# A change to a kernel

A Trainium2 kernel in raw Bass. Each change is traced through the code before it is run; then its result is given, and at the end why.

## The inputs

From the reference program:

~~~python
kernel_name = 'mk_macaron_d1_jaxref_r4_7b093c'
~~~

The reference program's inputs, by name, type and shape:

~~~text
L0_attn_hidden_states: float32 [4, 2048, 256]
L0_attn_Wq: float32 [256, 256]
L0_attn_Wk: float32 [256, 256]
L0_attn_Wv: float32 [256, 256]
L0_attn_Wo: float32 [256, 256]
L0_attn_W1: float32 [256, 128]
L0_attn_b1: float32 [128]
L0_attn_W2: float32 [128, 256]
L0_attn_b2: float32 [256]
L0_ffn_router_w: float32 [16, 256]
L0_ffn_router_bias: float32 [16]
L0_ffn_up_proj: float32 [16, 256, 128]
L0_ffn_gate_proj: float32 [16, 256, 128]
L0_ffn_down_proj: float32 [16, 128, 256]
L0_ffn_sh_gate: float32 [256, 256]
L0_ffn_sh_up: float32 [256, 256]
L0_ffn_sh_down: float32 [256, 256]
~~~

## The kernel

This version passes the check below. Parts that the changes do not touch are left out, as marked.

~~~python
from contextlib import ExitStack
import concourse.bass as bass
from concourse import mybir
F32 = mybir.dt.float32
F32R = mybir.dt.float32r
BF16 = mybir.dt.bfloat16
I32 = mybir.dt.int32
U32 = mybir.dt.uint32
U16 = mybir.dt.uint16
ALU = mybir.AluOpType
ACT = mybir.ActivationFunctionType
AX = mybir.AxisListType
ds = bass.ds
P = 128
B, S, D = 4, 2048, 256
KC = D // P
NE = 16
# ... lines 18 to 21 left out
PARTS = {0: ((0, 1), (2, 3)), 1: ((0, 1), (2,), (3,))}
def part_of(layer, b):
    return next(n for n, p in enumerate(PARTS[layer]) if b in p)
def part_pairs(batches):
    return (len(batches) * 2 * S // P + NE) // 2
EA = max(sum(part_pairs(p) for p in parts) for parts in PARTS.values())
# ... lines 28 to 31 left out
LARGEST = [max(part_pairs(parts[n]) for parts in PARTS.values() if n < len(parts)) for n in range(3)]
# ... lines 33 to 42 left out
NS = 4
class Signal:
    def __init__(self, sem, per=1, head=4):
        self.sem, self.per, self.head = sem, per, head
    def done(self, g, k=None):
        return (g + self.head) * self.per + (self.per if k is None else k)
    def freed(self, g, n):
        return (g - n + self.head + 1) * self.per
def steps(eng, n, todo, spans=None, end=None, head=None, between=None, tail=None):
    last = max(lag for lag, _ in todo)
    head = head or (last + NS - 1) // NS * NS
    loops = (n - head) // NS
    def turn(i, r, inside):
        for lag, step in todo:
            if inside or 0 <= i - lag < n:
                step(i - lag, (r - lag) % NS)
    for i in range(head):
        turn(i, i % NS, False)
        if between:
            between(i)
    first = head
    for bodies, extra, enter in spans or [(loops, None, None)]:
        if enter:
            enter()
        if not bodies:
            continue
        with eng.Fori(0, bodies) as j:
            for r in range(NS):
                turn(j * NS + (first + r), r, True)
            if extra:
                extra(j)
        first += bodies * NS
    if end:
        end()
    for i in range(first, n + last):
        turn(i, i % NS, False)
        if tail:
            tail(i - n)
def macaron_kernel(nc, x_in, wq, wk, wv, wo, w1, b1, w2, b2, rw_t, rbias, up, gate, down,
                   shg_t, shu_t, shd_t, out, plan):
    ctx = ExitStack()
    with ctx:
        def sb(name, shape, dt=F32):
            return ctx.enter_context(nc.sbuf_tensor(name, shape, dt))
        def signal(name, per=1, head=4):
            return Signal(ctx.enter_context(nc.semaphore(name)), per, head)
# ... lines 89 to 92 left out
        ys = [nc.dram_tensor(f"slot_results{i}", [2 * n * P, D], F32).ap() for i, n in enumerate(LARGEST)]
# ... lines 94 to 97 left out
        ys_v = [a.rearrange("(g t p) d -> g p t d", t=2, p=P) for a in ys]
        down_low_d = nc.dram_tensor("expert_down_low_parts", [P, NE * D], F32).ap()
# ... lines 100 to 102 left out
        down_raw = over("expert_down_raw", [P, NE, D], shared_at)
        ed_l = over("expert_down_low", [P, NE, D], shared_at, F32R)
# ... lines 105 to 140 left out
        rows, outs = ring[:, 0:NS], ring[:, NS:2 * NS]
# ... lines 142 to 161 left out
        def exps_of(n):
            s_ = n % SELF_SLOTS
            return pt_packed[:, s_ * 3 * P:(s_ + 1) * 3 * P] if s_ < 5 else \
                flat((work[:, 0], outs[:, NS - 1])[s_ - 5])[:, 0:3 * P]
# ... lines 166 to 224 left out
        table = sb("experts_of_four_pairs", [1, EA // 4], I32)
# ... lines 226 to 228 left out
        raw_split = signal("raw_split", 2, 4)
# ... lines 230 to 232 left out
        phase_done = {e: signal(f"phase_done_{e}", 1, 0) for e in ("pe", "act", "dve")}
# ... lines 234 to 236 left out
        outs_stored = [signal(f"results_stored{i}", 16, 0) for i in range(NS)]
# ... lines 238 to 256 left out
        table_ready = signal("expert_table_ready", 1, 0)
# ... lines 258 to 268 left out
        e_tr = signal("slot_rows_transposed")
# ... lines 270 to 277 left out
        down_in = [signal(f"expert_down_in{i}", 16, 0) for i in range(2)]
        down_split = signal("expert_down_split", 2, 0)
        down_kept = signal("expert_down_low_kept", 16, 0)
        down_back = signal("expert_down_low_back", 16, 0)
        e_dn = signal("expert_down_multiplied")
        e_out = signal("expert_rows_ready")
# ... lines 284 to 324 left out
        count = {"T": 0, "E": 0, "C": 0, "R": 0, "A": 0}
        all_pairs = 0
        phases = []
        groups = combined = tables = starts = 0
        stored_of = {}
        for n, (kind, layer, b, last) in enumerate(plan):
            ph = {"kind": kind, "layer": layer, "b": b, "n": n, "ring": all_pairs}
            ph["ln"] = count["T"] + count["A"]
            ph["e_before"] = count["E"]
            ph["tokens_before"] = count["R"]
            ph["combined"] = combined
            if kind == "E":
                ph.update(e=count["E"], r=n, parts=[])
                for part in b:
                    batches = PARTS[layer][part]
                    first = sum(part_pairs(p) for p in PARTS[layer][:part])
                    ph["parts"].append({"n": part, "batches": batches, "pairs": part_pairs(batches), "first": first,
                                        "table": sum(len(PARTS[q]) for q in range(layer)) + part + 1,
                                        "lists": sum(len(PARTS[q]) for q in range(layer)) + part + 1,
                                        "normed": layer * B + batches[-1] + 1})
                    all_pairs += part_pairs(batches)
                    count["E"] += part_pairs(batches)
                    for q in batches:
                        stored_of[layer, q] = all_pairs
                ph["pairs"] = sum(p["pairs"] for p in ph["parts"])
                ph["first"] = ph["parts"][0]["first"]
            else:
                part = part_of(layer, b)
                ph.update(par=b % 2, r=count["R"], start=PARTS[layer][part][0] == b, end=PARTS[layer][part][-1] == b,
                          first=sum(part_pairs(p) for p in PARTS[layer][:part]), table=tables, part=part)
            if kind == "T":
# ... lines 356 to 360 left out
                tables += ph["end"]
            elif kind == "A":
# ... lines 363 to 366 left out
            elif kind == "C":
# ... lines 368 to 372 left out
            ph["chained"] = bool(kind == "T" and n and phases[-1]["kind"] == "T")
            ph["joined"] = bool(kind == "T" and n and phases[-1]["kind"] == "A")
            groups += {"T": 3 if ph["chained"] or ph["joined"] else 2, "A": PB // 2 + 1}.get(kind, 0)
            phases.append(ph)
        for ph in phases:
            after = phases[ph["n"] + 1] if ph["n"] + 1 < len(phases) else {"kind": ""}
            ph["opens"] = after if after["kind"] == "A" or after["kind"] == "T" and after["joined"] else None
            ph["next"] = phases[ph["n"] + 1] if ph["kind"] == "T" and phases[ph["n"] + 1]["kind"] == "T" else None
            ph["hosts"] = None
            before = [q for q in phases[:ph["n"]] if q["layer"] == ph["layer"] and q["kind"] in "TE"]
            if ph["kind"] == "T" and before and before[-1]["kind"] == "T":
                ph["hosts"] = before[-1]
            if ph["kind"] == "E" and before[-1]["b"] not in ph["parts"][0]["batches"]:
                ph["hosts"] = before[-1]
        for ph in phases:
            before = phases[ph["n"] - 1] if ph["n"] else {"chained": False}
            ph["late"] = before["hosts"] if ph["kind"] == "E" and before["chained"] else None
            ph["begun"] = HOSTED_LATE if ph["late"] else HOSTED if ph["hosts"] else NS
        def inverse_width(ph):
            return 2 * part_pairs(range(PARTS[ph["layer"]][ph["part"]].index(ph["b"]) + 1))
        def fence(eng, me, n):
            for other in phase_done:
                if other != me and n:
                    eng.wait_ge(phase_done[other].sem, n)
# ... lines 397 to 399 left out
        def ln_group(ph, i):
            return ph["ln_groups"] + next(n for n, (a, b) in enumerate(groups_of(ph)) if a <= i < b)
        def table_late(ph):
            return phases[ph["n"] - 1]["hosts"] is not None
        def last_of(ph, n):
            return ph["last"][n] if isinstance(n, int) else (ph["last"][0][0], n)
# ... lines 406 to 415 left out
        def _(sp):
            for m, w in enumerate((shg_t, shu_t)):
# ... lines 418 to 428 left out
            def load_rows(ph, i, s):
                sp.wait_ge(c_out.sem, c_out.freed(ph["c"] + i, NS))
                sp.dma_start(rows[:, s], acc_v[ph["b"] * PB + i]).then_inc(rows_in[s].sem, 16)
            def store_rows(ph, i, s):
                sp.wait_ge(a_out.sem, a_out.done(ph["a"] + i))
                sp.dma_start(acc_v[ph["b"] * PB + i], outs[:, s]).then_inc(outs_stored[s].sem, 16)
            def load_sum(ph, n):
                (b, i), l = last_of(ph, n), ph["combined"] + n
                if n == 0:
                    if ph["kind"] == "T":
                        sp.wait_ge(a_out.sem, a_out.done(phases[ph["n"] - 1]["a"] + 3))
                    else:
                        for s in range(NS):
                            sp.wait_ge(norm_stored[s].sem, 32 * ph["tokens_before"])
                if l >= 2 and (n >= 2 or ph["kind"] != "T"):
                    sp.wait_ge(sums_stored[n % 2].sem, 8 * (l - n % 2))
                sp.dma_start(last_rows_of(ph, n), acc_v[b * PB + i]).then_inc(sums_in[n % 2].sem, 16)
            def store_sum(ph, n):
# ... lines 447 to 452 stand in the diff
                    if n + 2 < len(ph["last"]):
                        load_sum(ph, n + 2)
            def next_tokens(ph):
                sp.wait_ge(c_out.sem, c_out.done(ph["c"] + PB - 1))
                for s in range(NS):
                    sp.wait_ge(outs_stored[s].sem, used(ph, s, s))
                load_tokens(phases[ph["n"] + 1], range(NS))
            def load_tokens(ph, pairs):
                src, first = acc_v if ph["layer"] else x_v, ph["b"] * PB
                for i in pairs:
                    sp.dma_start(ring[:, i], src[first + i]).then_inc(token_in[i].sem, 16)
            def tokens(ph):
                before = phases[ph["n"] - 1]["kind"] if ph["n"] else ""
                after = phases[ph["n"] + 1]
                if ph["joined"]:
                    for i in range(NS, PB):
                        sp.wait_ge(outs_stored[i - NS].sem, used(phases[ph["n"] - 1], i, i - NS))
                        load_tokens(ph, [i])
                else:
                    load_tokens(ph, range({"": 0, "T": PB}.get(before, NS), PB))
                def load_when_stored(i):
                    sp.wait_ge(token_stored[i].sem, 16 * (ph["r"] + 1))
                    load_tokens(after, [i])
                for i in range(PB):
                    if ph["n"] == 0:
                        for e in range(i * NE // PB, (i + 1) * NE // PB):
                            load_expert(e)
                    sp.wait_ge(ln_rows.sem, ln_rows.done(ph["ln"] + i))
# ... lines 481 to 495 stand in the diff
                        load_when_stored(i - 1)
                    if ph["opens"] and 2 <= i < 2 + NS:
                        sp.wait_ge(token_stored[i - 2].sem, 16 * (ph["r"] + 1))
                        load_rows(after, i - 2, i - 2)
                if after["kind"] == "T":
                    load_when_stored(PB - 1)
                if ph["n"] == 0:
# ... lines 503 to 510 stand in the diff
                for m, w in enumerate((gate, up)):
                    sp.dma_start(raw[:, k % 4, :, m * EH:(m + 1) * EH],
                                 w[e].rearrange("(k p) h -> p k h", p=P)).then_inc(raw_in[k % 4].sem, 16)
            for ph in phases:
# ... lines 515 to 524 stand in the diff
                if ph["chained"] or ph["joined"]:
                    tokens(ph)
                    continue
                if ph["n"]:
                    for other in phase_done:
                        sp.wait_ge(phase_done[other].sem, ph["n"])
                for s in range(NS):
                    sp.wait_ge(outs_stored[s].sem, ph["ring"] * (16 // NS))
                for sig in token_stored:
                    sp.wait_ge(sig.sem, 16 * ph["tokens_before"])
                if ph["kind"] == "T":
                    tokens(ph)
                elif ph["kind"] == "A":
                    if ph["last"]:
                        load_sum(ph, 0)
                        load_sum(ph, 1)
                    for i in range(NS, PB):
                        load_rows(ph, i, i % NS)
                    for i in range(PB - 1):
                        if ph["last"]:
                            exchange_sums(ph, LAST_ADDED[i])
                        if i:
                            store_rows(ph, i - 1, (i - 1) % NS)
                        if i == PB - 2 and ph["opens"]["last"]:
                            load_sum(ph["opens"], 0)
                            load_sum(ph["opens"], 1)
                        if i == NS:
# ... lines 552 to 560 stand in the diff
                    exchange_sums(ph, range(PB))
                elif ph["kind"] == "C":
                    for i in range(PB):
                        sp.dma_start(ring[:, i], acc_v[ph["b"] * PB + i]).then_inc(token_in[i].sem, 16)
                    for i in range(PB):
                        sp.wait_ge(c_out.sem, c_out.done(ph["c"] + i))
                        sp.dma_start(out_v[ph["b"] * PB + i], ring[:, i]).then_inc(token_stored[i].sem, 16)
            for s in range(NS):
                sp.wait_ge(outs_stored[s].sem, all_pairs * (16 // NS))
            for sig in token_stored:
                sp.wait_ge(sig.sem, 16 * (count["R"] + 1))
        @block.gpsimd
        def _(gp):
            def made(ins):
                ins.then_inc(gp_step.sem, 1)
                made.n += 1
                gp.wait_ge(gp_step.sem, made.n)
            made.n = 0
            gp.sem_inc(raw_split.sem, raw_split.head * raw_split.per)
# ... lines 580 to 628 left out
            for k in range(NE + 3):
                e = k - 2
                gp.wait_ge(raw_in[k % 4].sem, 16 * sum(loads[k % 4:k + 1:4]))
                hi, lo = (sg_h[:, k], sg_l[:, k]) if k < 2 else (eg_h[:, e], eg_l[:, e]) if e < NE else (wq_h[:], wq_l[:])
                gp.tensor_copy(hi, raw[:, k % 4]).then_inc(raw_split.sem, 1)
                gp.wait_ge(raw_split.sem, raw_split.done(k, 1))
                gp.tensor_tensor(lo, raw[:, k % 4], hi.bitcast(F32), ALU.subtract).then_inc(raw_split.sem, 1)
            for k in range(DOWN_PARTS):
                n = (k + DOWN_PARTS // 2) % DOWN_PARTS
                part = slice(n * NE // DOWN_PARTS, (n + 1) * NE // DOWN_PARTS)
                gp.wait_ge(down_in[2 * n // DOWN_PARTS].sem, 16)
                gp.tensor_copy(ed_h[:, part], down_raw[:, part]).then_inc(down_split.sem, 1)
                gp.wait_ge(down_split.sem, 2 * k + 1)
                gp.tensor_tensor(ed_l[:, part], down_raw[:, part], ed_h[:, part].bitcast(F32), ALU.subtract)\
                    .then_inc(down_split.sem, 1)
            def results_stored(layer, b):
                for s in range(NS):
                    gp.wait_ge(outs_stored[s].sem, stored_of[layer, b] * (16 // NS))
            def gather_pair(into, sig, layer, b, i):
                part = part_of(layer, b)
                for t in range(2):
                    for k in range(2):
                        gp.indirect_dma_start(
                            into[:, t, k, :], None, ys[part],
                            bass.IndirectOffsetOnAxis(ap=slot[:, b, k, 2 * i + t:2 * i + t + 1], axis=0))\
                            .then_inc(sig.sem, 16)
            def last_pair(ph, n):
                (b, i), l = last_of(ph, n), ph["combined"] + n
                if n == 0:
                    results_stored(1, b)
                    if ph["kind"] == "T":
                        gp.wait_ge(c_out.sem, c_out.done(phases[ph["n"] - 1]["c"] + PB - 1))
                    else:
                        gp.wait_ge(phase_done["pe"].sem, ph["n"])
# ... lines 663 to 677 left out
            def gather_all(ph):
                results_stored(1, ph["b"])
                gp.wait_ge(phase_done["pe"].sem, ph["n"])
                for i in range(PB):
                    for t in range(2):
                        for k in range(2):
                            gp.indirect_dma_start(
                                final_rows[:, i, t, k, :], None, ys[ph["part"]],
                                bass.IndirectOffsetOnAxis(ap=slot[:, ph["b"], k, 2 * i + t:2 * i + t + 1], axis=0))\
                                .then_inc(finals_in[i].sem, 16)
            def slot_rows(ph):
                first = 0
                begin = ph["pairs"] - 2 * PB + NS
                for part in ph["parts"]:
                    gp.wait_ge(list_ready.sem, part["lists"])
                    for s in range(NS):
                        gp.wait_ge(norm_stored[s].sem, 32 * part["normed"])
                    for i in range(first, first + part["pairs"]):
                        if i < NS:
                            gp.wait_ge(token_stored[i].sem, 16 * ph["tokens_before"])
                        gp.wait_ge(e_tr.sem, e_tr.freed(ph["e"] + i, NS))
                        for t in range(2):
                            page = 2 * (ph["first"] + i) + t
                            gp.indirect_dma_start(rows[:, i % NS, t, :], None, norm_d[0:(part["batches"][-1] + 1) * S],
# ... lines 702 to 705 left out
                    first += part["pairs"]
                if ph["last"]:
                    for n in range((ph["pairs"] - begin) // 2, PB):
# ... lines 709 to 717 left out
            for ph in phases:
                if ph["opens"] and ph["kind"] != "A":
                    if ph["kind"] == "E":
                        slot_rows(ph)
                    gather(ph["opens"], 0, 2)
                if ph["kind"] == "T" and ph["hosts"]:
                    gp.wait_ge(placed.sem, ph["hosts"]["r"] + 1)
                    for n in range(INVERSE if ph["next"] or not ph["chained"] else BEGUN_LATE):
                        build(ph["hosts"], n)
                elif ph["kind"] == "T" and ph["last"]:
                    for n in range(len(ph["last"])):
                        last_pair(ph, n)
                elif ph["kind"] == "E" and not ph["opens"]:
                    slot_rows(ph)
                elif ph["kind"] == "A":
                    gather(ph, 2, PB)
                elif ph["kind"] == "C":
# ... lines 735 to 738 left out
        def _(act):
            for sig in (ln_rows, tr_high, gu_tanh, e_high, e_tanh, e_hth, e_out, a_high, a_qh, a_mt, x_exp, s_xf, s_kh, s_va,
                        s_hc, s_cm, s_ckh, s_vc, s_exp):
                act.sem_inc(sig.sem, sig.head * sig.per)
# ... lines 743 to 748 left out
                act.wait_ge(norm_stored[i % NS].sem, 16 * (2 * ph["r"] + i // NS))
                apply_norm(ph, i, ring[:, i], xn[:, i % NS])
            def token_high(ph, i):
                g, k = ph["t"] + i, i % 2
                act.wait_ge(tr_pe.sem, tr_pe.done(g))
                act.wait_ge(gu_pe.sem, gu_pe.freed(g, 2))
                act.activation(flat(xt_h[:, k]), bank[k][:], ACT.Copy)\
                    .then_inc(tr_high.sem, 1)
            def attention_high(ph, i):
                act.wait_ge(a_tr.sem, a_tr.done(ph["a"] + i))
                act.activation(flat(xt_h[:, 0]), bank[0][:], ACT.Copy).then_inc(a_high.sem, 1)
            def first_high(ph):
                attention_high(ph, 0)
                act.activation(flat(xf), bank[0][:], ACT.Copy).then_inc(s_xf.sem, 1)
            def attention_apply(ph, i):
# ... lines 764 to 769 stand in the diff
                    g = ph["t"] + i
                    for h in range(SH // P):
                        act.wait_ge(gu_pe.sem, gu_pe.done(g, h + 1))
                        act.activation(th[:, h], bank[2 + h][:, 0:2 * P], ACT.Silu).then_inc(gu_tanh.sem, 1)
                if not ph["chained"] and not ph["joined"]:
                    apply(ph, 0)
                    apply(ph, 1)
                for i in range(PB + 1):
                    if i < PB and not (i == 0 and ph["chained"] or i < 2 and ph["joined"]):
                        high(ph, i)
                    if i == PB and ph["next"]:
                        high(ph["next"], 0)
                    if i:
# ... lines 783 to 788 stand in the diff
                    act.wait_ge(dn_pe.sem, dn_pe.done(ph["t"] + PB - 2))
                    attention_apply(ph["opens"], 0)
                    first_high(ph["opens"])
                act.drain().then_inc(phase_done["act"].sem, 1)
                act.wait_ge(route.sem, ph["route"] + ROUTE_D)
                act.activation(wexp[:, 1, :], wexp[:, 0, :], ACT.Exp).then_inc(route_act.sem, 1)
# ... lines 795 to 800 stand in the diff
                    act.wait_ge(e_gu.sem, e_gu.freed(g, 2))
                    act.activation(flat(xt_h[:, k]), bank[k][:], ACT.Copy)\
                        .then_inc(e_high.sem, 1)
                def tanh(i, s):
                    g, k = ph["e"] + i, s % 2
                    act.wait_ge(e_gu.sem, e_gu.done(g))
                    act.wait_ge(e_hid.sem, e_hid.freed(g, 2))
                    act.activation(th[:, k].rearrange("p (t n) -> p t n", t=2),
                                   bank[2 + k][:].rearrange("p (t m n) -> p t m n", t=2, m=2)[:, :, 0, :],
                                   ACT.Silu).then_inc(e_tanh.sem, 1)
                def result(i, s):
                    g = ph["e"] + i
                    act.wait_ge(e_dn.sem, e_dn.done(g))
                    act.wait_ge(outs_stored[s].sem, used(ph, i, s) - 16)
                    act.activation(flat(outs[:, s]), bank[6 + s % 2][:], ACT.Copy)\
                        .then_inc(e_out.sem, 1)
                def turned_high(i, s):
# ... lines 818 to 821 left out
                into, before = [None], 0
                def store(i, s):
                    part, start = into[0]
                    act.wait_ge(e_out.sem, e_out.done(ph["e"] + i))
                    act.dma_start(ys_v[part["n"]][ds(i - start, 1)].rearrange("a p t d -> p (a t) d"), outs[:, s])\
                        .then_inc(outs_stored[s].sem, 16)
                def part_begins(part, start):
                    def enter():
                        into[0] = part, start
                    return enter
                spans = []
                for part in ph["parts"]:
                    before += part["pairs"]
                    spans.append((part["pairs"] // NS - (before == ph["pairs"]), None,
                                  part_begins(part, before - part["pairs"])))
                def tail(i):
# ... lines 838 to 844 stand in the diff
                b = ph["a"] // PB
                def apply(i):
                    if i < PB:
                        attention_apply(ph, i)
                def high(i):
                    attention_high(ph, i)
                def queries_high(i):
                    a = ph["a"] + i
                    act.wait_ge(a_q.sem, a_q.done(a))
                    act.activation(flat(q_h[:, i % 2]), bank[1][:], ACT.Copy).then_inc(a_qh.sem, 2)
                def maxima(i):
                    a = ph["a"] + i
                    act.wait_ge(a_mtr.sem, a_mtr.done(a))
                    act.activation(mt[:], bank[0][:, 0:2 * P], ACT.Copy).then_inc(a_mt.sem, 1)
                def exps(i):
# ... lines 860 to 898 left out
                def self_exps():
                    for n in range(H):
                        act.wait_ge(s_st.sem, s_st.done(b, n + 1))
                        if n == SELF_SLOTS - 1:
                            act.wait_ge(token_stored[PB - 1].sem, 16 * ph["tokens_before"])
                            act.wait_ge(outs_stored[NS - 1].sem, ph["ring"] * (16 // NS))
# ... lines 905 to 908 left out
                        if n == 3:
                            high(1)
# ... lines 911 to 916 left out
                high(2)
                apply(3)
                for i in range(1, PB):
# ... lines 920 to 932 left out
                    if i + 2 < PB:
                        high(i + 2)
                    apply(i + 3)
            for ph in phases:
                if not ph["chained"]:
                    fence(act, "act", ph["n"])
                {"T": tokens, "E": experts, "C": lambda ph: None, "A": attention}[ph["kind"]](ph)
                if ph["kind"] != "T":
                    act.drain().then_inc(phase_done["act"].sem, 1)
        @block.vector
        def _(dve):
            for sig in (ln_stats, ln_small, tr_low, logits_dve, chosen, last_out, gu_hid, t_out, e_low, e_hid, e_ht, c_out, a_low,
                        a_ql, a_den, a_norm, a_out, x_mx, s_kl, s_hm, s_ckl, s_mx):
                dve.sem_inc(sig.sem, sig.head * sig.per)
# ... lines 947 to 975 left out
            def tokens(ph):
# ... lines 977 to 1009 left out
                hosted = route_slots(ph["hosts"], bank[1 if ph["chained"] else 5]) if ph["hosts"] else None
                listed_late = phases[ph["n"] - 1]["hosts"] if ph["chained"] else None
# ... lines 1012 to 1072 left out
                if not ph["next"]:
                    if hosted and not ph["chained"]:
                        list_slots(ph["hosts"])
                    weight_differences()
                dve.drain().then_inc(phase_done["dve"].sem, 1)
# ... lines 1078 to 1080 left out
            def layer_norm(ph, i):
# ... lines 1082 to 1102 left out
                for _ in range(NEWTON):
# ... lines 1104 to 1218 left out
            def list_slots(ph):
# ... lines 1220 to 1222 left out
                if ph["end"]:
                    dve.wait_ge(words_pe.sem, ph["table"] + 1)
# ... lines 1225 to 1228 left out
                if ph["end"]:
                    pairs, first = part_pairs(PARTS[ph["layer"]][ph["part"]]), ph["first"]
                    dve.wait_ge(list_step.sem, list_step.done(r, 3))
                    dve.tensor_copy(listed[:, 2 * first:2 * (first + pairs)], listed_f[:, 0:2 * pairs])                        .then_inc(list_ready.sem, 1)
                    dve.tensor_copy(table[:, first // 4:(first + pairs) // 4].bitcast(U16),
                                    bank[5][0:1, WORDS:WORDS + pairs // 2]).then_inc(table_ready.sem, 1)
            def experts(ph):
# ... lines 1236 to 1256 left out
                host, between = ph["hosts"], None
                hosted = route_slots(host, bank[5]) if host else None
                if host and ph["combined"]:
                    for sig in sums_stored:
                        dve.wait_ge(sig.sem, 8 * ph["combined"])
                def between(i):
                    if ph["late"]:
                        for n in range(BEGUN_LATE + 3 * i, min(BEGUN_LATE + 3 * i + 3, INVERSE)):
                            build(ph["late"], n)
                        if i == LATE - 1:
                            list_slots(ph["late"])
                        i -= LATE
                    if 0 <= i < ROUTE_CHUNKS:
                        next(hosted)
                    for n in range(3 * (i - ROUTE_CHUNKS), 3 * (i - ROUTE_CHUNKS) + 3):
                        if 0 <= n < INVERSE:
                            build(host, n)
                    if i == LISTED_AT:
                        list_slots(host)
                begun = ph["begun"]
                summed = PB // 2 if ph["last"] else 0
                def tail(i):
                    if ph["opens"] and -2 <= i <= 0:
                        attention_head(ph["opens"], i + 2)
                bodies = (ph["pairs"] - begun) // NS - summed - (ph["opens"] is not None)
                spans = [(bodies, None, None), (summed, sum_two, None)]
                steps(dve, ph["pairs"], [(0, low), (1, hidden), (2, turned)], spans=spans, head=begun,
                      between=between if host else None, tail=tail)
# ... lines 1285 to 1289 left out
            def add_results(results, sig, b, i, g, src, dst):
                for t in range(2):
                    dve.scalar_tensor_tensor(src(t), results[:, t, 0, :],
                                             wts[:, b, 0, ds(2 * i + t, 1)], src(t),
                                             ALU.mult, ALU.add).then_inc(sig.sem, 1)
                for t in range(2):
                    dve.wait_ge(sig.sem, sig.done(g, 1 + t))
                    dve.scalar_tensor_tensor(dst(t), results[:, t, 1, :],
                                             wts[:, b, 1, ds(2 * i + t, 1)], src(t),
# ... lines 1299 to 1311 left out
            def attention(ph):
# ... lines 1313 to 1346 left out
                def add(i):
                    a, s = ph["a"] + i, i % NS
                    dve.wait_ge(a_wo.sem, a_wo.done(a))
                    dve.wait_ge(outs_stored[s].sem, used(ph, i, s) - 16)
                    dve.tensor_tensor(flat(outs[:, s]), output_bank(ph, i)[:], flat(xa(i)[:]), ALU.add)\
# ... lines 1352 to 1424 left out
            for ph in phases:
                if not ph["chained"]:
                    fence(dve, "dve", ph["n"])
                {"T": tokens, "E": experts, "C": combine, "A": attention}[ph["kind"]](ph)
                if ph["kind"] != "T":
                    dve.drain().then_inc(phase_done["dve"].sem, 1)
        @block.tensor
        def _(pe):
            for sig in (inverted, tr_pe, logits_pe, gu_pe, dn_pe, e_tr, e_gu, e_htr, e_dn, a_tr, a_q, a_mtr,
                        a_wo, x_sm, x_st, x_pv, s_kv, s_h, s_cp, s_ckv, s_sm, s_st, s_pv):
                pe.sem_inc(sig.sem, sig.head * sig.per)
# ... lines 1436 to 1444 left out
            def keep_busy(into, n):
                for _ in range(n):
                    pe.matmul(into[:].rearrange("p (a k) -> p a k", k=P), ones_b[:],
                              mask_q[:].unsqueeze(1).broadcast_to([P, 4, P]), start=True, stop=True)
            def three(out_, lh, ll, rh, rl, first, last):
                pe.matmul(out_, lh, rh, start=first, stop=False)
# ... lines 1451 to 1457 left out
            def invert(ph, a, b):
# ... lines 1459 to 1463 left out
                if b == INVERSE and ph["end"]:
# ... lines 1465 to 1467 left out
            def token_turn(ph, i):
# ... lines 1469 to 1471 left out
                if i == 3 and ph["chained"]:
                    r = ph["hosts"]
                    pe.wait_ge(route.sem, r["route"] + ROUTE_PICKED + ROUTE_RESET_FIRST * r["start"] + 2)
                turn_pair(lambda t, c: xn[:, i % NS, t, c * P:(c + 1) * P], k, tr_pe.sem)
            def token_gate_up(ph, i):
                g, k = ph["t"] + i, i % 2
                pe.wait_ge(tr_low.sem, tr_low.done(g))
                if isinstance(i, int) and i == 0:
                    pe.wait_ge(raw_split.sem, raw_split.done(1))
# ... lines 1481 to 1498 left out
            def tokens(ph):
                turn = token_turn
                def down_(i, s):
# ... lines 1502 to 1509 left out
                listed_late = phases[ph["n"] - 1]["hosts"] if ph["chained"] else None
                inverted_by = INVERTED_CHAINED if ph["chained"] else INVERTED_BY
                for i in range(PB + 2):
                    if i < PB and not (i == 0 and ph["chained"] or i < 2 and ph["joined"]):
                        turn(ph, i)
                    if i == PB and ph["next"]:
                        turn(ph["next"], 0)
                    if i == 2 and ph["chained"]:
                        pe.wait_ge(tr_low.sem, tr_low.done(ph["t"] + 1))
                        ranks(ph["hosts"], bank[1])
                    if 1 <= i <= PB and not (i == 1 and ph["joined"]):
                        token_gate_up(ph, i - 1)
                    if i >= 2:
                        down_(i - 2, (i - 2) % NS)
                    if i == PB + 1 and ph["opens"]:
                        keep_busy(bank[2], 9)
                        rows_turned(ph["opens"], 0)
                        keep_busy(bank[2], 5)
                        queries(ph["opens"], 0)
                    if listed_late and i < 4:
                        invert(listed_late, INVERTED_LATE[i], INVERTED_LATE[i + 1])
                    if ph["hosts"]:
                        if i == 1 and not ph["chained"]:
                            ranks(ph["hosts"], bank[5])
                        if i >= 4:
                            invert(ph["hosts"], inverted_by[i - 4], inverted_by[i - 3])
                pe.drain().then_inc(phase_done["pe"].sem, 1)
            def experts(ph):
                keep_busy(bank[2], 16 if table_late(ph) else 4)
                pe.wait_ge(table_ready.sem, ph["parts"][0]["table"])
                if ph["layer"] == 0:
                    pe.wait_ge(raw_split.sem, raw_split.done(NE + 1))
# ... lines 1542 to 1561 stand in the diff
                    pe.wait_ge(e_low.sem, e_low.freed(g, 2))
                    turn_pair(lambda t, c: rows[:, s, t, c * P:(c + 1) * P], k, e_tr.sem)
                def gate_up(i, s):
# ... lines 1565 to 1571 stand in the diff
                            m = three(bank[2 + k][:, t * 2 * EH:(t + 1) * 2 * EH],
                                      xt_h[:, k, c, t * P:(t + 1) * P], xt_l[:, k, c, t * P:(t + 1) * P],
                                      wh[:, c, :], wl[:, c, :], c == 0, c == KC - 1)
                    m.then_inc(e_gu.sem, 1)
                def turn_hidden(i, s):
                    g, k = ph["e"] + i, s % 2
                    pe.wait_ge(e_hid.sem, e_hid.done(g))
                    pe.wait_ge(e_ht.sem, e_ht.freed(g, 1))
                    for t in range(2):
                        m = turned(bank[4][:, t * P:(t + 1) * P], hid[:, k, t * P:(t + 1) * P])
                    m.then_inc(e_htr.sem, 1)
                def down_(i, s):
# ... lines 1584 to 1596 stand in the diff
                        if BEGUN_LATE <= n < INVERSE:
                            invert(ph["late"], n, min(n + 3, INVERSE))
                        i -= LATE
                    if i == 1:
                        ranks(ph["hosts"], bank[5])
# ... lines 1602 to 1614 stand in the diff
                    queries(ph["opens"], 0)
            def attention(ph):
                if ph["a"] == 0:
                    pe.wait_ge(parity_step.sem, 2)
                b = ph["a"] // PB
                context(b)
                self_scores(ph["a"], b, 0)
                compressed(b)
                keep_busy(bank[0], 6)
                self_scores(ph["a"], b, 1)
                compressed_keys_values(b)
                self_scores(ph["a"], b, 2)
                self_scores_turned(ph, b)
                scores(ph, 1)
                rows_turned(ph, 2)
# ... lines 1630 to 1654 left out
            def queries(ph, i):
                a = ph["a"] + i
                if a == 0:
                    pe.wait_ge(attn_in.sem, 16 * 8)
                    pe.wait_ge(raw_split.sem, raw_split.done(NE + 2))
# ... lines 1660 to 1722 left out
            def self_scores(a, b, w):
# ... lines 1724 to 1732 left out
                for j, (c, m_) in enumerate(heads):
# ... lines 1734 to 1740 left out
            def self_scores_turned(ph, b):
# ... lines 1742 to 1750 left out
                def score(w):
                    c, m_ = waves[w]
                    parts = ((0, slice(0, 2 * P), slice(0, 2 * P)), (1, slice(P, 2 * P), slice(2 * P, 3 * P)))
                    for t, queries_, cols in parts:
                        keys = slice(t * P, (t + 1) * P)
                        for n, (k_, q_) in enumerate(((k_h, q_h), (k_h, q_l), (k_l, q_h))):
# ... lines 1757 to 1803 left out
            def scores_turned(ph, i):
                for c in range(2):
                    cols = slice(c * 2 * P, (c + 1) * 2 * P)
                    for n, (k_, q_) in enumerate(((kc_h, q_h), (kc_h, q_l), (kc_l, q_h))):
# ... lines 1808 to 1829 left out
            for ph in phases:
                if not ph["chained"]:
                    fence(pe, "pe", ph["n"])
                {"T": tokens, "E": experts, "C": lambda ph: None, "A": attention}[ph["kind"]](ph)
                if ph["kind"] != "T":
                    pe.drain().then_inc(phase_done["pe"].sem, 1)
def flat(a):
    n = len(a.shape)
    if n == 2:
        return a
    names = " ".join("abcd"[:n - 1])
    return a.rearrange(f"p {names} -> p ({names})")
# ... lines 1842 to 1857 left out
DOWN_PARTS = 8
LAST_AMONG = {5: (0, 1), 6: (2,), 7: (3, 4, 5, 6, 7)}
LAST_ADDED = ((0,), (1,), (2,), (), (3, 4), (5, 6), (7,), ())
def make_plan():
    plan = [("T", 0, b, ()) for b in range(B)] + [("E", 0, (0, 1), ())]
    for b in range(B - 1):
        plan += [("A", 0, b, ()), ("T", 1, b, ())]
    pairs = [[(b, i) for i in range(PB)] for b in range(B)]
    return plan + [("E", 1, (0,), ()), ("A", 0, B - 1, pairs[0]), ("T", 1, B - 1, pairs[1]), ("E", 1, (1, 2), pairs[2]),
# ... lines 1867 to 1886 left out
~~~

## The check

Each version is built for the chip and then run in the instruction-level simulator with its race detector on. The run must end, and the outputs must be finite and agree with the reference within bounds. A version can fail by a data race, a semaphore race, a deadlock, NaN or inf, wrong values, a read of memory that it has not written, or a refusal by the build. The simulator fills memory that was never written with NaN and refuses most reads of bytes that still belong to an earlier tile.

## Change 1, to the kernel above

~~~diff
--- before.py
+++ after.py
@@ -447,6 +447,17 @@
                 (b, i), l = last_of(ph, n), ph["combined"] + n
                 sp.wait_ge(last_out.sem, last_out.done(l))
                 sp.dma_start(out_v[b * PB + i], last_rows_of(ph, n)).then_inc(sums_stored[n % 2].sem, 16)
+            def store_slots(ph):
+                opening = ph["pairs"] - 3 - NS
+                first = 0
+                for part in ph["parts"]:
+                    for i in range(first, first + part["pairs"]):
+                        if opening <= i < opening + NS:
+                            sp.wait_ge(e_tr.sem, e_tr.done(ph["e"] + i + 3))
+                            load_rows(ph["opens"], i - opening, i - opening)
+                        sp.wait_ge(e_out.sem, e_out.done(ph["e"] + i))
+                        sp.dma_start(ys_v[part["n"]][i - first], outs[:, i % NS]).then_inc(outs_stored[i % NS].sem, 16)
+                    first += part["pairs"]
             def exchange_sums(ph, some):
                 for n in some:
                     store_sum(ph, n)
@@ -481,15 +492,6 @@
                     sp.dma_start(norm_v[ph["b"] * PB + i], xn[:, i % NS]).then_inc(norm_stored[i % NS].sem, 16)
                     if ph["last"]:
                         exchange_sums(ph, [0, 1] if i == 0 else range(i + 1, min(i + 2, PB)))
-                    if ph["n"] == 1 and i == 0:
-                        sp.wait_ge(raw_split.sem, raw_split.done(NE + 2))
-                        sp.dma_start(down_raw[:, 0:NE // 2], down[0:NE // 2].rearrange("e p d -> p e d"))\
-                            .then_inc(down_in[0].sem, 16)
-                    if after["kind"] == "E" and ph["layer"] and i == 2:
-                        sp.wait_ge(phase_done["pe"].sem, ph["n"])
-                        sp.wait_ge(phase_done["act"].sem, ph["n"])
-                        sp.wait_ge(down_kept.sem, 16)
-                        sp.dma_start(flat(ed_l[:]).bitcast(F32), down_low_d).then_inc(down_back.sem, 16)
                     sp.wait_ge(t_out.sem, t_out.done(ph["t"] + i))
                     sp.dma_start(acc_v[ph["b"] * PB + i], ring[:, i]).then_inc(token_stored[i].sem, 16)
                     if after["kind"] == "T" and i >= 1:
@@ -503,8 +505,6 @@
                     k = NE + 2
                     sp.wait_ge(raw_split.sem, raw_split.freed(k, 4))
                     sp.dma_start(raw[:, k % 4], wq.rearrange("(k p) n -> p k n", p=P)).then_inc(raw_in[k % 4].sem, 16)
-                    sp.dma_start(down_raw[:, NE // 2:NE], down[NE // 2:NE].rearrange("e p d -> p e d"))\
-                        .then_inc(down_in[1].sem, 16)
             def load_expert(e):
                 k = e + 2
                 sp.wait_ge(raw_split.sem, raw_split.freed(k, 4))
@@ -515,10 +515,6 @@
                 if ph["kind"] == "A":
                     for sig in token_stored:
                         sp.wait_ge(sig.sem, 16 * ph["tokens_before"])
-                    if phases[ph["n"] - 1]["kind"] == "E":
-                        for i in range(NS):
-                            sp.wait_ge(e_tr.sem, e_tr.done(ph["e_before"] - NS + i))
-                            load_rows(ph, i, i)
                 if ph["kind"] == "T" and ph["n"] and phases[ph["n"] - 1]["kind"] == "E":
                     sp.wait_ge(e_tr.sem, e_tr.done(ph["e_before"] - 1))
                     load_tokens(ph, range(NS))
@@ -552,9 +548,8 @@
                             next_tokens(ph)
                     store_rows(ph, PB - 2, (PB - 2) % NS)
                     store_rows(ph, PB - 1, (PB - 1) % NS)
-                elif ph["kind"] == "E" and not ph["layer"]:
-                    sp.wait_ge(down_split.sem, 2 * DOWN_PARTS)
-                    sp.dma_start(down_low_d, flat(ed_l[:]).bitcast(F32)).then_inc(down_kept.sem, 16)
+                elif ph["kind"] == "E" and ph["opens"]:
+                    store_slots(ph)
                 elif ph["kind"] == "E" and ph["last"]:
                     load_sum(ph, 0)
                     load_sum(ph, 1)
@@ -764,6 +759,18 @@
                 if i > 1:
                     act.wait_ge(a_tr.sem, a_tr.done(ph["a"] + i - 2))
                 apply_norm(ph, i, xa(i), xln[:, i % 2])
+            def move_down(ph, i):
+                if ph["n"] == 0 and i == 2:
+                    act.dma_start(down_raw[:, NE // 2:NE], down[NE // 2:NE].rearrange("e p d -> p e d"))\
+                        .then_inc(down_in[1].sem, 16)
+                if ph["n"] == 1 and i == 0:
+                    act.wait_ge(raw_split.sem, raw_split.done(NE + 2))
+                    act.dma_start(down_raw[:, 0:NE // 2], down[0:NE // 2].rearrange("e p d -> p e d"))\
+                        .then_inc(down_in[0].sem, 16)
+                if phases[ph["n"] + 1]["kind"] == "E" and ph["layer"] and i == 2:
+                    act.wait_ge(phase_done["pe"].sem, ph["n"])
+                    act.wait_ge(down_kept.sem, 16)
+                    act.dma_start(flat(ed_l[:]).bitcast(F32), down_low_d).then_inc(down_back.sem, 16)
             def tokens(ph):
                 apply, high = token_apply, token_high
                 def tanh(i):
@@ -783,6 +790,7 @@
                         tanh(i - 1)
                     if i + 2 < PB:
                         apply(ph, i + 2)
+                    move_down(ph, i)
                     if i >= PB - 1 and ph["next"]:
                         apply(ph["next"], i - PB + 1)
                 if ph["opens"]:
@@ -795,6 +803,9 @@
             def experts(ph):
                 for s in range(NS, PB):
                     act.wait_ge(token_stored[s].sem, 16 * ph["tokens_before"])
+                if not ph["layer"]:
+                    act.wait_ge(down_split.sem, 2 * DOWN_PARTS)
+                    act.dma_start(down_low_d, flat(ed_l[:]).bitcast(F32)).then_inc(down_kept.sem, 16)
                 def high(i, s):
                     g, k = ph["e"] + i, s % 2
                     act.wait_ge(e_tr.sem, e_tr.done(g))
@@ -838,7 +849,7 @@
                     if i == 1 and ph["opens"]:
                         act.wait_ge(e_htr.sem, e_htr.done(ph["e"] + ph["pairs"] - 1))
                         attention_apply(ph["opens"], 0)
-                steps(act, ph["pairs"], [(4, store), (0, high), (1, tanh), (2, turned_high), (3, result)], spans=spans, tail=tail)
+                steps(act, ph["pairs"], ([] if ph["opens"] else [(4, store)]) + [(0, high), (1, tanh), (2, turned_high), (3, result)], spans=spans, tail=tail)
                 if ph["opens"]:
                     first_high(ph["opens"])
             def attention(ph):
@@ -1542,20 +1553,23 @@
                     pe.wait_ge(down_split.sem, 2 * DOWN_PARTS)
                 else:
                     pe.wait_ge(down_back.sem, 16 * (1 + sum(p["kind"] == "E" and p["layer"] for p in phases[:ph["n"]])))
-                words = pe.alloc_register(f"words{ph['n']}")
-                known = {}
-                def keep():
-                    known["old"] = known["new"] = pe.snap(words, min_val=0, max_val=2 ** 31 - 1)
-                def recall(i, s):
-                    if s == 0 and not (isinstance(i, int) and i == 0):
-                        keep()
+                words = [pe.alloc_register(f"words{ph['n']}_{n}") for n in range(max(p["pairs"] for p in ph["parts"]) // NS)]
+                firsts = {sum(p["pairs"] for p in ph["parts"][:n]): p for n, p in enumerate(ph["parts"])}
+                known, chosen_of = {}, {}
                 def look_up(i, s):
-                    if s == 0:
-                        pe.reg_load(words, table[0:1, ds((i + ph["first"]) // NS, 1)])
-                        known["new"] = pe.snap(words, min_val=0, max_val=2 ** 31 - 1)
-                def experts_of(s, lag):
-                    word = known["old" if s > (s + lag) % NS else "new"]
-                    return [(word >> 4 * (2 * s + t)) & (NE - 1) for t in range(2)]
+                    if i in firsts:
+                        part = firsts[i]
+                        count_, at = part["pairs"] // NS, part["first"] // NS
+                        pe.wait_ge(table_ready.sem, part["table"])
+                        pe.reg_load(words[:count_], table[0:1, at:at + count_])
+                        for n in range(count_):
+                            known[i // NS + n] = words[n]
+                def experts_of(i):
+                    if i not in chosen_of:
+                        word = pe.snap(known[i // NS], min_val=0, max_val=2 ** 31 - 1)
+                        chosen_of[i] = [pe.snap((word >> 4 * (2 * (i % NS) + t)) & (NE - 1), min_val=0, max_val=NE - 1)
+                                        for t in range(2)]
+                    return chosen_of[i]
                 def turn(i, s):
                     g, k = ph["e"] + i, s % 2
                     pe.wait_ge(slots_in[s].sem, (i - s + ph["e"]) * (32 // NS) + 32)
@@ -1565,7 +1579,7 @@
                     g, k = ph["e"] + i, s % 2
                     pe.wait_ge(e_low.sem, e_low.done(g))
                     pe.wait_ge(e_hid.sem, e_hid.freed(g, 2))
-                    for t, e in enumerate(experts_of(s, 1)):
+                    for t, e in enumerate(experts_of(i)):
                         wh = eg_h[:, ds(e, 1)].rearrange("p a k n -> p (a k) n")
                         wl = eg_l[:, ds(e, 1)].rearrange("p a k n -> p (a k) n")
                         for c in range(KC):
@@ -1584,13 +1598,12 @@
                     g, k = ph["e"] + i, s % 2
                     pe.wait_ge(e_ht.sem, e_ht.done(g))
                     pe.wait_ge(e_out.sem, e_out.freed(g, 2))
-                    for t, e in enumerate(experts_of(s, 3)):
+                    for t, e in enumerate(experts_of(i)):
                         m = three(bank[6 + k][:, t * D:(t + 1) * D],
                                   ht_h[:, k, t * P:(t + 1) * P], ht_l[k][:, t * P:(t + 1) * P],
                                   ed_h[:, ds(e, 1), :].rearrange("p a d -> p (a d)"),
                                   ed_l[:, ds(e, 1), :].rearrange("p a d -> p (a d)"), True, True)
                     m.then_inc(e_dn.sem, 1)
-                firsts = {sum(p["pairs"] for p in ph["parts"][:n]): p for n, p in enumerate(ph["parts"])}
                 def host(i):
                     if ph["late"]:
                         n = BEGUN_LATE + 3 * (i - 2)
@@ -1602,13 +1615,8 @@
                     n = 3 * (i - ROUTE_CHUNKS - 2)
                     if 0 <= n < INVERSE:
                         invert(ph["hosts"], n, min(n + 3, INVERSE))
-                def between(i):
-                    if ph["hosts"]:
-                        host(i)
-                    if i + 1 in firsts:
-                        pe.wait_ge(table_ready.sem, firsts[i + 1]["table"])
-                steps(pe, ph["pairs"], [(0, recall), (0, turn), (1, gate_up), (0, look_up), (2, turn_hidden), (3, down_)],
-                      spans=[(0, None, None)], end=keep, head=ph["pairs"], between=between)
+                steps(pe, ph["pairs"], [(0, turn), (1, gate_up), (0, look_up), (2, turn_hidden), (3, down_)],
+                      spans=[(0, None, None)], head=ph["pairs"], between=host if ph["hosts"] else None)
                 if ph["opens"]:
                     rows_turned(ph["opens"], 0)
                     keep_busy(bank[2], 6)
~~~

### Trace

1. The diff, hunk by hunk.
- SP gains `store_slots(ph)`: result stores `outs` to `ys_v`, plus `load_rows` for the opened attention phase; uses `e_tr`, `e_out`, `outs_stored`, `rows_in`.
- SP `tokens` loses both `down_raw` loads and the `down_back` reload, with waits on `raw_split`, `phase_done` pe and act, `down_kept`.
- SP loses the A-after-E `load_rows` block; its E branch changes from the `down_low_d` save to `store_slots`.
- ACT gains `move_down` (`down_in`, `down_back`) and the `down_kept` save in `experts`.
- ACT `steps` drops `(4, store)` when `ph["opens"]`.
- PE `look_up` loads all of a part's words into several registers; `experts_of(i)` snaps and caches; the `table_ready` wait moves from `between` into `look_up`.

2. Sizes and plan. `part_pairs` gives 40 for two batches and 24 for one. The printed plan has T at n=0..3, E at 4 (parts 40+40, 80 pairs), A/T at 5..10, E at 11 (40 pairs), A at 12, T at 13, E at 14 (24+24). E4 and E11 are followed by A, so `opens` holds; E14 is preceded by T13, and what follows is left out of view, but the printed `elif ph["kind"] == "E" and ph["last"]` still takes it, and its ACT stores stay if it opens nothing.

3. Does `store_slots` store the right rows? For E4, i=0..39 goes to part 0 at index i; i=40 gives first=40, index 0 of part 1; i=79 gives index 39. The old ACT code used `i - start` with the same starts. `ys_v[n][k]` is p,t,d and `outs[:, s]` is p,t,d. Before each store SP waits `e_out.done(ph["e"] + i)`, which ACT raises on completion of `result(i)`. ACT's `result(i+4)` waits `used(ph, i + 4, s) - 16` on `outs_stored[s]`, which is now raised from SP by the same 16. Each slot has one store in flight, so increments stay ordered.

4. Can SP stall the pipeline at the opening rows? For 80 pairs, `opening` = 73. At i=73 SP waits `e_tr.done` of 76 before storing 73. PE's turn 76 runs `turn(76)` before `down_(73)`, after `down_(72)` of turn 75. `down_(72)` waits `e_out` of 70, and `result(70)` waits the store of 66. SP has stored through 72. At i=76 it waits for item 79, whose turn follows `down_(75)`, needing `e_out` of 73 and the store of 69. No cycle. Slots: 76 % 4 = 0 = i - opening, so row slot 0 is refilled after its last transpose; gp's last gather into it was awaited by PE through `slots_in`. For 40 pairs, opening 33, 36 % 4 = 0 as well.

5. The removed A block stood after `token_stored >= 16 * tokens_before`. Is `acc_v` still safe to read? SP's E phase passes the common waits first, `for sig in token_stored: sp.wait_ge(sig.sem, 16 * ph["tokens_before"])`, and an E phase adds nothing to `count["R"]`, so the value equals the A phase's. That closes it. `load_rows` keeps its own `c_out.freed` wait.

6. ACT `steps` without lag 4: last falls from 4 to 3 and head stays (3+3)//4*4 = 4. Spans for E4 are 10 and 9 bodies: 4+40+36 = 80, so the ending turns are 80, 81, 82. `tail` gets 0, 1, 2, and the `i == 1` case still fires. In the loop every lag has i-lag ≥ 1. For E11: 10-1 = 9 bodies, 4+36 = 40.

7. The `down_raw` second half at n=0, i=2 carries no wait. What did the old place rely on? It followed `raw_split.freed(18, 4)` and all `t_out` of phase 0. The load of the first half waits `raw_split.done(NE + 2)`, which fits an overlap with `raw` in that half only: 4 slots of 2 KiB against 8 KiB. By i=2 ACT has passed `tanh(1)`, so `gu_pe` of token 1 and through PE `raw_split.done(1)` hold, and gp has passed the code before its splitting loop. What else lies at `shared_at` in phase 0 is left out, so a residual risk remains here.

8. The first half at n=1, i=0: ACT waits for all 19 raw splits. The last raw load is SP's `wq` load after its n=0 loop, which needs `t_out` of the last token of phase 0. That needs `tanh(PB-1)`, done by ACT at i=PB of phase 0. PE's turn PB of phase 0 needs `apply(next, 0)`, also done by ACT in phase 0. SP therefore gets there without ACT's phase 1, and gp splits independently. The wait ends. gp then takes parts 4..7 on `down_in[1]` and 0..3 on `down_in[0]`, both supplied.

9. The `down_back` reload at n=10 and n=13 loses the wait on `phase_done["act"]`. Could the DMA overtake ACT's own attention work in the shared bytes? An ACT-queue issue is not held by ACT's datapath, so program order alone does not suffice. ACT does wait `phase_done["pe"] >= n`; its visible attention outputs (`exps` tiles, `q_h`, `xt_h` among them) feed PE work ahead of that drain, and ACT is FIFO per the Trainium skill's PSUM page. It has also passed `tanh(1)`'s wait on PE. This is ordered as far as printed lines show. PE has finished phase n-1 without needing ACT's later turns, so no hang.

10. The save in `experts` at E4: ACT waits `down_split >= 16` (8 parts × 2), the value PE waits for too. gp finishes the split before its phase loop. The DMA reads `ed_l` while PE reads it, which is harmless. `down_kept` reaches 16 before n=10. Who guards A5's overwrite of these bytes is left out, as it was for the SP version.

11. PE words: E4 allocates 10 registers, E11 10, E14 6. `look_up(0)` reads `table[0:1, 0:10]`; `look_up(40)` reads 10:20; layer 1 reads 0:10, 10:16, 16:22, and EA//4 = 88//4 = 22. In bounds. The waits inside `look_up` precede each load.

12. Is a word overwritten too early? In turn 40 the order is `turn(40)`, `gate_up(39)`, `look_up(40)`. `gate_up(39)` snaps `words[9]` first, and `down_(37)`, `down_(38)`, `down_(39)` use `chosen_of`, already snapped. In turn 41 `gate_up(40)` reads `known[10]` = words[0], freshly loaded. All i are Python ints since `head=ph["pairs"]`. Nibble shift 4*(2*(i%4)+t) is at most 28, as before.

13. Registers: a snapped pair lives from `gate_up(i)` to `down_(i)`, two turns, on top of ten words. The Trainium skill does not say how many a sequencer has, nor how many one `reg_load` may fill; a build refusal there cannot be excluded.

14. `between=host` keeps the hosted matmuls in place; the later `table_ready` wait for part 1 comes after `turn(40)`, and hosted work runs in earlier turns.

15. Weighing: no printed line gives a race, hang or wrong index. The riskiest new access is the unwaited `down_raw` load at n=0, i=2, held only by the earlier `gu_pe.done` wait in `tanh(1)`; next is register pressure on PE. The forecast is a pass.

Verdict before the run: it passes the check (chance of passing: 72 in 100).

### Result

The version failed with a data race.

~~~text
RaceCondition: Single-core race (core 0)
WRITE(raw_weights_49) without proper synchronization with prior op READ(expert_down_low_51) that updates expert_down_low_kept to 16, but this WRITE only waited on expert_down_low_kept >= 0. The prior op is SDMA packets on HWDGE queue of Activation (qActDynamicHW) engines 0,1,2,3,4,5,6,7,8,9,10,11,12,13,14,15 (#2 on engine 0).
Prior Instruction I-4358 : ACT DMACopy wait:S[expert_down_split]>=16 out=[dt.float32@expert_down_low_parts_set:[[4096, 128], [1, 4096]]] in=[dt.float32@expert_down_low_51_set:[[4096, 128], [1, 4096]]] queue=qActDynamicHW mode=Copy oob_is_err=True cce_op=AluOpType.bypass single_packet=False ant_dge_precooked=True  update:S[expert_down_low_kept]+=16
Current Instruction I-4573 : ACT Activation out=[dt.float32@raw_weights_49_set+1536:[[2048, 128], [1, 512]]] in=[dt.float32@bank0_set:[[512, 128], [1, 512]], 0, 1, 0] func=ActivationFunctionType.Copy  update:S[context_evacuated]++1
~~~

## Trying a fix

The message names ACT's save of `ed_l` in E4, a DMA that raises `expert_down_low_kept` to 16, and a later ACT copy from `bank0` into `raw_weights_49` that waited on that semaphore only for 0. Step 10 left this guard open. The save used to go on SP's queue ahead of `load_rows` for A5. Within one ring a later packet's write comes after an earlier packet's read, so a wait on `rows_in` likely covered the save. The change moves the save to ACT's queue, and with `(4, store)` dropped nothing printed there follows it. A repair can make the overwriting engines wait for `down_kept`. ACT's `tail(0)` precedes `turned_high(79)`, hence PE's last `down_` and every `phase_done`. The reload in `move_down` also lost its wait for ACT's completed phase, which is restored.

~~~diff
--- before.py
+++ after.py
@@ -770,4 +770,5 @@
                 if phases[ph["n"] + 1]["kind"] == "E" and ph["layer"] and i == 2:
                     act.wait_ge(phase_done["pe"].sem, ph["n"])
+                    act.wait_ge(phase_done["act"].sem, ph["n"])
                     act.wait_ge(down_kept.sem, 16)
                     act.dma_start(flat(ed_l[:]).bitcast(F32), down_low_d).then_inc(down_back.sem, 16)
@@ -847,4 +848,6 @@
                                   part_begins(part, before - part["pairs"])))
                 def tail(i):
+                    if i == 0 and ph["opens"]:
+                        act.wait_ge(down_kept.sem, 16)
                     if i == 1 and ph["opens"]:
                         act.wait_ge(e_htr.sem, e_htr.done(ph["e"] + ph["pairs"] - 1))
~~~

After `tail(0)` of E4, ACT's writes follow the save's read, and the fences carry that to PE and DVE. The save waits only for `down_split`, so the new wait ends; in E11 the count is already 16. ACT's own drain has raised `phase_done` by n before n=10 and n=13, so that wait ends too. What remains is a left-out access that leaned on SP's ring order for a moved load, or a later fault hidden by the first. A pass is more likely. Chance of passing: 77 in 100.

The patched version passed the check.

The pass confirms that the wait in `tail(0)` closes the reported race; no run was made on a chip. It cures the fault and keeps every move of the change, but blocks ACT before `result(78)`, `turned_high(79)` and `result(79)`, although the reported write comes later. The restored `phase_done["act"]` wait was not tested alone, and ACT's own `drain` already stands before it. That SP's `rows_in` gave the order rests on left-out lines. Printed DMAs do follow the save on ACT's queue, the `down_back` reload at n=10 among them, but none comes before the reported write, which ACT issues for A5 at the end of E4.

## Why change 1 failed

A writer may count on a DMA's read of its source being over after a wait for its full completion count, or for that of a later DMA whose packets write behind it on every ring it used. Neither the issuing engine's program order nor `act.drain()` shows that, and in change 1 no wait of either kind reached ACT's copy. The Trainium skill's DMA page makes that semaphore the ordering a kernel author has. Before the change, SP's later `load_rows` packets, ring by ring on the same engines, most likely lent the order. The hazard is real on a chip, though with 80 pairs of work between, a corrupted save is improbable.

The trace in hindsight. Step 10 went wrong. It checked only the readers ("The DMA reads `ed_l` while PE reads it, which is harmless") and then set the overwrite aside with "Who guards A5's overwrite of these bytes is left out, as it was for the SP version". That treats a move between queues as neutral. The copy kept in `down_low_d` and its reload through `down_back` were the sign that the bytes are reused in between.

Step 15 ranked the unwaited `down_raw` load and register pressure as the risks. The patched version keeps both unchanged, and its run shows neither failing. Step 9's dropped `phase_done["act"]` wait was restored there, so the run does not test that step's reasoning.

To carry over. When a DMA moves to another issuing queue, find what later overwrites its source and which completion wait reaches that writer; check whether later DMAs on the old queue were supplying that order.
